# A change to a kernel

A Trainium2 kernel in raw Bass. Each change is traced through the code before it is run; then its result is given, and at the end why.

## The inputs

From the reference program:

~~~python
kernel_name = 'mk_adaln_d1_jaxref_r8_f4a0f6'
~~~

The reference program's inputs, by name, type and shape:

~~~text
L0_attn_x: float32 [2, 1024, 256]
L0_attn_Wq: float32 [256, 2048]
L0_attn_bq: float32 [2048]
L0_attn_Wk: float32 [256, 2048]
L0_attn_bk: float32 [2048]
L0_attn_Wv: float32 [256, 2048]
L0_attn_bv: float32 [2048]
L0_attn_Wo: float32 [2048, 256]
L0_attn_bo: float32 [256]
L0_ffn_wq_gate: int32 [704, 256]
L0_ffn_s_gate: float32 [704]
L0_ffn_wq_up: int32 [704, 256]
L0_ffn_s_up: float32 [704]
L0_ffn_wq_down: int32 [256, 704]
L0_ffn_s_down: float32 [256]
L0_c: float32 [2, 256]
L0_wmod: float32 [256, 1536]
~~~

## The kernel

This version passes the check below. Parts that the changes do not touch are left out, as marked.

~~~python
from contextlib import ExitStack
import numpy as np
import concourse.bass as bass
from concourse import mybir
F32 = mybir.dt.float32
F32R = mybir.dt.float32r
BF16 = mybir.dt.bfloat16
I32 = mybir.dt.int32
ALU = mybir.AluOpType
ACT = mybir.ActivationFunctionType
AX = mybir.AxisListType.X
P = 128
BATCH, SEQ, DIM = 2, 1024, 256
HEADS, DH = 16, 128
INNER = HEADS * DH
HID = 704
TOK = BATCH * SEQ
KT = DIM // P
NQ = SEQ // P
NTT = TOK // P
CH = 512
NCH = TOK // CH
HM = (HID + P - 1) // P
HLAST = HID - (HM - 1) * P
PAIRS = HEADS // 2
UNITS = 2 * BATCH
TILES = UNITS * NQ
EPS = 1e-5
SCALE = DH ** -0.5
WHOLE = 256.0
ZERO_POINT = 128.0
MASKED = -3.0e38
COL_BQ, COL_BK, COL_BV = 0, HEADS, 2 * HEADS
COL_C = 3 * HEADS
COL_SG = COL_C + BATCH * KT
COL_SU = COL_SG + HM
COL_SD = COL_SU + HM
NCOLS = COL_SD + KT
SROWS = NCOLS - COL_SG
MOD_SA, MOD_CA, MOD_SB, MOD_CB, MOD_GA, MOD_GB = (KT * j for j in range(6))
LATE_PAIRS = [(which, p) for p in range(HM // 2) for which in range(2)]
DOWN_PAIRS = HM // 2
GU = 8
GU_F32 = 4
MOMENTS_AT = {9: 3}
# ... lines 46 to 52 stand in the diff
P_BLOCKS = 18
T_GROUPS = [(t + 4) // 4 for t in ORDER]
T_FIRST = [sum(T_GROUPS[:s]) for s in range(NQ)]
T_UNIT = sum(T_GROUPS)
ALL_UNITS = PAIRS * UNITS
WQ, WK, WV, WO = range(4)
TENSOR_PLAN = """make:K0+ make:Q0+ scores:0 turn:6.0- turn:7.0- scores:1 scores:2 turn:7.1- make:P0- turn:0.0
        make:P1- scores:3 turn:1.0 make:W00- make:K1+ scores:4 turn:1.1 make:W01- turn:2.0 make:Q1+
        make:W10- scores:5 turn:3.0 make:W11- turn:3.1 make:V0 turn:4.0 scores:6 make:V1 turn:5.0 scores:7
        turn:5.1"""
SCALAR_PLAN = """out:K0+ exp:7- turn:6.0- exp:0 split:V out:Q0+ turn:7.0- turn:7.1- high:P0- turn:0.0 exp:1 exp:2
        high:P1- high:K0+ high:Q0+ turn:1.0 out:K1+ turn:1.1 split:K exp:3 turn:2.0 exp:4 out:Q1+ turn:3.0
        split:Q exp:5 turn:3.1 turn:4.0 high:V0 high:K1+ high:V1 turn:5.0 exp:6 split:O turn:5.1 high:Q1+"""
VECTOR_PLAN = """max:0 turn:6.0- turn:7.0- turn:7.1- max:1 low:P0- add:K0+ max:2 turn:0.0 add:Q0+ low:P1- max:3
        sum:W00- turn:1.0 max:4 sum:W01- turn:1.1 turn:2.0 sum:W10- max:5 turn:3.0 sum:W11- add:K1+ turn:3.1
        turn:4.0 max:6 low:V0 add:Q1+ low:V1 max:7 turn:5.0 turn:5.1"""
POOL_PLAN = """rotate:K0+ split:V rotate:Q0+ low:K0+ low:Q0+ rotate:K1+ split:K rotate:Q1+ split:Q low:K1+ low:Q1+
        split:O"""
PLANS_30 = {
    TENSOR_PLAN: """make:K0+ make:Q0+ scores:0 turn:6.0- turn:7.0- scores:1 scores:2 turn:7.1- make:P0- turn:0.0
        make:P1- scores:3 turn:1.0 make:W00- make:K1+ scores:4 turn:1.1 make:W01- turn:2.0 make:Q1+
        make:W10- scores:5 turn:3.0 make:W11- make:L0 turn:3.1 make:L1 turn:4.0 scores:6 make:L2 make:L3 turn:5.0 scores:7
        make:L4 turn:5.1 make:L5""",
    SCALAR_PLAN: """out:K0+ exp:7- turn:6.0- exp:0 out:Q0+ turn:7.0- turn:7.1- float:3 high:P0- turn:0.0 exp:1 exp:2
        high:P1- high:K0+ high:Q0+ turn:1.0 out:K1+ turn:1.1 exp:3 turn:2.0 exp:4 out:Q1+ turn:3.0
        exp:5 turn:3.1 out:L0 turn:4.0 out:L1 high:K1+ out:L2 turn:5.0 out:L3 exp:6 turn:5.1 out:L4 high:Q1+ out:L5""",
    VECTOR_PLAN: """largest:0 max:0 turn:6.0- turn:7.0- turn:7.1- max:1 low:P0- add:K0+ max:2 turn:0.0 add:Q0+ largest:1
        low:P1- max:3 sum:W00- turn:1.0 max:4 sum:W01- turn:1.1 turn:2.0 sum:W10- max:5 turn:3.0 sum:W11- add:K1+ turn:3.1
        turn:4.0 max:6 largest:2 add:Q1+ max:7 turn:5.0 turn:5.1"""}
PLANS_31 = {
    TENSOR_PLAN: """make:K0+ make:Q0+ scores:0 turn:6.0- turn:7.0- scores:1 scores:2 turn:7.1- make:P0- turn:0.0
        make:P1- scores:3 turn:1.0 make:W00- make:X scores:4 turn:1.1 make:W01- make:D0 turn:2.0
        make:W10- scores:5 turn:3.0 make:W11- turn:3.1 make:D1 turn:4.0 scores:6 make:D2 turn:5.0 scores:7 turn:5.1""",
    SCALAR_PLAN: """out:K0+ exp:7- turn:6.0- exp:0 out:Q0+ turn:7.0- turn:7.1- high:P0- turn:0.0 exp:1 exp:2
        high:P1- turn:1.0 turn:1.1 exp:3 out:D0 turn:2.0 exp:4 turn:3.0
        exp:5 normal:0 turn:3.1 out:D1 turn:4.0 normal:1 exp:6 normal:2 turn:5.0 out:D2 turn:5.1 normal:3""",
    VECTOR_PLAN: """max:0 turn:6.0- turn:7.0- turn:7.1- max:1 low:P0- max:2 turn:0.0 largest:3
        low:P1- max:3 sum:W00- turn:1.0 width:X max:4 sum:W01- turn:1.1 moments:0 turn:2.0 sum:W10- max:5 turn:3.0
        sum:W11- newton:0 turn:3.1 turn:4.0 max:6 max:7 turn:5.0 turn:5.1"""}
ENDING = {
    TENSOR_PLAN: """turn:6.0- make:H0 turn:7.0- make:H1 turn:7.1- make:P0- make:P1- ffn:0 make:W00- make:W01- ffn:1
# ... lines 94 to 101 stand in the diff
def unit_plan(plan, u):
    out = []
    last = {ALL_UNITS - 3: UNIT_29, ALL_UNITS - 2: PLANS_30, ALL_UNITS - 1: PLANS_31, ALL_UNITS: ENDING}
    plan = last.get(u, {}).get(plan, plan)
    for token in plan.split():
        what, name = token.rstrip("+-").split(":")
        v = u + {"+": 1, "-": -1}.get(token[-1], 0)
        if what == "split":
            which = "QKVO".index(name)
            n = v // UNITS + (which != WO)
            if v % UNITS == (0 if which == WO else 2) and n < PAIRS and v < ALL_UNITS:
# ... lines 113 to 119 stand in the diff
                out.append((what, v, ("qk", v, int(name[0] == "K"), int(name[1]))))
            elif v == ALL_UNITS and what in ("make", "out") and name[1] == "0":
                out.append((what, v, ("gate", "KQ".index(name[0]))))
        elif name[0] == "V":
            piece = ("v", 2 * (v // UNITS) + 1 + v % UNITS // 2, v % 2 * 2 + int(name[1]))
            if v >= 0 and piece[1] < 2 * PAIRS:
                out.append((what, v, piece))
        elif v == -1 and name[0] == "P":
            out.append((what, v, ("v", 0, 2 + int(name[1]))))
        elif 0 <= v < ALL_UNITS:
            if name[0] == "P":
                out.append((what, v, ("pv", v, int(name[1]))))
            elif name[0] == "W":
                out.append((what, v, ("wo", v, int(name[1]), int(name[2]))))
            else:
                out.append((what, v, tuple(int(x) for x in name.split("."))))
    return out
FIRST_QK = [("qk", 0, 1, 0), ("qk", 0, 0, 0), ("qk", 0, 1, 1), ("qk", 0, 0, 1)]
FIRST_V = [("v", 0, 0), ("v", 0, 1)]
BEFORE_LOOP = FIRST_QK + FIRST_V + [piece for what, _, piece in unit_plan(TENSOR_PLAN, 0) if what == "make"]
PIECES = FIRST_QK + FIRST_V + [piece for u in range(ALL_UNITS + 1) for what, _, piece in unit_plan(TENSOR_PLAN, u)
                               if what == "make"]
PIECE_AT = {piece: n for n, piece in enumerate(PIECES)}
RANK = {piece: sum(other[0] == piece[0] for other in PIECES[:n]) for piece, n in PIECE_AT.items()}
PER_PASS = {"qk": 4 * UNITS, "v": 2 * UNITS, "pv": 2 * UNITS, "wo": 4 * UNITS, "gate": 0, "late": 0, "down": 0, "h": 0, "width": 0}
PIECES_PER_PASS = sum(PER_PASS.values())
class Span:
    def __init__(self, first, last, i=None):
        self.i = i
        self.units = range(first, last) if i is None else range(first + UNITS, last + UNITS)
    def work(self, plan):
        return [x for u in self.units for x in unit_plan(plan, u)]
    def count(self, n, per_round):
        return n if self.i is None else self.i * per_round + (n - per_round)
    def pieces(self, piece):
        return self.count(PIECE_AT[piece] + 1, PIECES_PER_PASS)
    def rank(self, piece, more=0):
        return self.count(RANK[piece] + more, PER_PASS[piece[0]])
    def bank(self, piece):
        return PIECE_AT[piece] % 2
    def before(self, piece):
        n = PIECE_AT[piece]
        return PIECES[n - 2] if n >= 2 else None
    def tiles(self, u, step):
        return self.count(u * NQ + step, TILES)
    def passes(self, n):
        return self.count(n, 1)
    def groups(self, u, step, more=0):
        return self.count(u * T_UNIT + T_FIRST[step] + more, UNITS * T_UNIT)
def unit_batch(u):
    return u // 2 % BATCH
def build(nc, x, wq, bq, wk, bk, wv, bv, wo, bo, wq_gate, s_gate, wq_up, s_up, wq_down, s_down, c, wmod,
          cos, sin, out):
    with ExitStack() as ctx:
        def sem(name):
            return ctx.enter_context(nc.semaphore(name))
        base = (nc.sbuf_base + 31) // 32 * 32
        KB = 1024
        A_HTH, A_HTL, A_Y = 0, 16 * KB, 32 * KB
        A_QK, A_V, A_PT = 48 * KB, 80 * KB, 112 * KB
        A_W, A_ROPE, A_RAW, A_P, A_SMALL = 148 * KB, 172 * KB, 188 * KB, 194 * KB, 194 * KB + 512 * P_BLOCKS
# ... lines 181 to 191 left out
        y = at("y", A_Y, [P, NTT, DIM], F32)
# ... lines 193 to 200 left out
        wo_hi = at("wo_hi", A_WO, [P, 2, DIM], F32R)
        wo_lo = at("wo_lo", A_WO + 2 * KB, [P, 2, DIM], F32R)
# ... lines 203 to 209 left out
        wo_raw = at("wo_raw", A_RAW + 4 * KB, [P, 2, DIM], F32)
# ... lines 211 to 225 left out
        newton = small("newton", [P, NTT], F32)
# ... lines 227 to 230 left out
        x_in = at("x_in", A_QK, [P, NTT, DIM], F32)
        wmod_a = at("wmod_a", A_QK + 24 * KB, [P, KT, 4, DIM], F32)
        xn = at("xn", A_PT, [P, NTT, DIM], F32)
        h32 = at("h32", A_PT + 28 * KB, [P, 4, CH], F32)
        wmod_g = at("wmod_g", A_V + 8 * KB, [P, KT, 2, DIM], F32)
        wo_all = at("wo_all", A_Y, [P, HEADS, DIM], F32)
# ... lines 237 to 241 left out
        bo_wide = at("bo_wide", A_P + 1536, [P, DIM], F32)
        x2 = at("x2", A_QK, [P, NTT, DIM], F32)
        int_main = [at("int_gate", A_HTH, [P, 4, DIM], I32), at("int_up", A_HTH + 8 * KB, [P, 4, DIM], I32)]
        f_main = [at("f_gate", A_HTH, [P, 4, DIM], F32), at("f_up", A_HTH + 8 * KB, [P, 4, DIM], F32)]
        int_rest = at("int_rest", A_HTL, [P, 2, HM - 4, DIM], I32)
        f_rest = at("f_rest", A_HTL, [P, 2, HM - 4, DIM], F32)
# ... lines 248 to 251 left out
        wd_hi = at("wd_hi", A_W, [P, HM, DIM], F32R)
        wd_full = at("wd_full", A_QK + 16 * KB, [P, HM, DIM], F32)
        h2_32 = [at("h2_32a", A_HTH + 4 * KB, [P, 2, CH], F32), at("h2_32b", A_HTH + 12 * KB, [P, 2, CH], F32),
                 at("h2_32c", A_V + 8 * KB, [P, 2, CH], F32), at("h2_32d", A_V + 12 * KB, [P, 2, CH], F32)]
        g_row = [at("ga_row", A_V + 22 * KB, [P, BATCH, DIM], F32), at("gb_row", A_QK + 22 * KB, [P, BATCH, DIM], F32)]
        xn2 = [at("xn2_0", A_HTL + 4 * KB, [P, 4, DIM], F32), at("xn2_1", A_HTL + 12 * KB, [P, 4, DIM], F32),
               at("xn2_2", A_V + 24 * KB, [P, 4, DIM], F32), at("xn2_3", A_V + 28 * KB, [P, 4, DIM], F32)]
        gu = [at("gu_a", A_ROPE + 11 * KB, [P, 2, CH], F32), at("gu_b", A_PT + 32 * KB, [P, 2, CH], F32)]
# ... lines 260 to 267 left out
        largest = small("largest", [P, 7], F32)
        largest_rest, largest_last = largest[:, 2:4], largest[:, 4:6]
# ... lines 270 to 304 left out
        dve_chain = sem("dve_chain")
# ... lines 306 to 314 left out
        piece_made = sem("piece_made")
        y_added = sem("y_added")
# ... lines 317 to 329 left out
        g_ready = sem("g_ready")
        ints_ready = [sem(f"int_{x}_ready") for x in ("gate", "up", "rest", "down")]
        x2_in_ready = [sem(f"x2_in_ready{n}") for n in range(NCH)]
        x2_ready = sem("x2_ready")
# ... lines 334 to 358 left out
        wmod_t = wmod.rearrange("(k p) (j d) -> p k j d", p=P, d=DIM)
# ... lines 360 to 374 left out
        def gu_at(n, size):
            return gu[n % GU_F32 // 2][0:size, n % 2, :]
# ... lines 377 to 388 left out
        def _(sp):
# ... lines 390 to 397 left out
            def load_mod(j, part, done):
                sp.dma_start(wmod_a[:, :, j, :], wmod_t[:, :, part, :]).then_inc(done, 16)
# ... lines 400 to 414 left out
            def swap_halves(ps, piece):
# ... lines 416 to 418 left out
                half = DH // 2
                for a, b in ((0, half), (half, 0)):
                    sp.dma_start(dst[a:a + half, q, :], src[b:b + half, q, :])\
# ... lines 422 to 443 left out
            sp.dma_start(bo_wide[:, :], bo.rearrange("(a n) -> a n", a=1).broadcast_to([P, DIM]))\
# ... lines 445 to 449 left out
            for j, part in enumerate((2, 5)):
                sp.dma_start(wmod_g[:, :, j, :], wmod_t[:, :, part, :]).then_inc(wmod_b_ready, 16)
# ... lines 452 to 456 left out
            sp.wait_ge(piece_made, PIECE_AT[("qk", ALL_UNITS - 3, 0, 1)] + 1)
# ... lines 458 to 462 left out
            run(Span(ALL_UNITS - 3, ALL_UNITS - 2))
# ... lines 464 to 466 left out
            run(Span(ALL_UNITS - 2, ALL_UNITS - 1))
            def load_x2(n):
                sp.dma_start(x2[:, 4 * n:4 * n + 4, :], x_t[:, 4 * n:4 * n + 4, :]).then_inc(x2_in_ready[n], 16)
            sp.wait_ge(scores_ready, (ALL_UNITS - 1) * NQ)
            load_x2(0)
            load_x2(1)
            sp.wait_ge(scores_ready, ALL_UNITS * NQ)
# ... lines 474 to 480 left out
        def _(pool):
            pool.memset(s_rows[:, :], 0.0).then_inc(zeroed, 1)
            pool.memset(largest[:, :], 0.0).then_inc(largest_cleared, 1)
# ... lines 484 to 494 left out
            def rotate(ps, piece):
                q, chunk = RANK[piece] % 2, piece[3]
                pool.wait_ge(swapped_ready[q], ps.count((RANK[piece] - 4) // 2 * 32 + 32, PER_PASS["qk"] // 2 * 32))
                cs = slice(chunk * CH, chunk * CH + CH)
                pool.tensor_tensor(swapped[:, q, :], swapped[:, q, :], sin_sb[:, cs], ALU.mult)
                pool.tensor_tensor(straight[:, q, :], straight[:, q, :], cos_sb[:, cs], ALU.mult).then_inc(rotated, 1)
# ... lines 501 to 504 left out
                pool.tensor_tensor(lo, rope_buffers(piece)[0][:, RANK[piece] % 2, :], hi.bitcast(F32), ALU.subtract)\
                    .then_inc(qk_ready, 1)
            w_low(WK, 0)
            w_low(WQ, 0)
            w_low(WV, 0)
            pool.wait_ge(tables_ready, 32)
            for n, piece in enumerate(FIRST_QK):
                buf = rope_buffers(piece)[1][:, n % 2, :]
                pool.wait_ge(first_swapped[n], 32)
                pool.tensor_tensor(buf, buf, sin_sb[:, piece[3] * CH:piece[3] * CH + CH], ALU.mult).then_inc(rotated, 1)
            def run(ps):
                for what, x, piece in ps.work(POOL_PLAN):
                    if what == "rotate":
                        rotate(ps, piece)
                    elif what == "low":
                        qk_low(ps, piece)
                    else:
                        w_low(x, ps.passes(piece))
            run(Span(0, 1))
            with pool.Fori(0, LAST) as i:
                run(Span(1, 1 + UNITS, i))
            run(Span(1 + LAST * UNITS, ALL_UNITS + 1))
            def residual(n, half):
                part = (slice(None), slice(4 * n, 4 * n + 4), slice(None))
                if half == 0:
                    pool.wait_ge(x2_in_ready[n], 16)
                    pool.tensor_tensor(y[part], y[part], g_row[0][:, n // 2, None, :].broadcast_to([P, 4, DIM]), ALU.mult)\
                        .then_inc(pool_chain, 1)
                else:
                    pool.wait_ge(pool_chain, 3 + n)
                    pool.tensor_tensor(x2[part], x2[part], y[part], ALU.add).then_inc(x2_ready, 1)
            pool.wait_ge(g_ready, 1)
            pool.wait_ge(y_added, 1 + 4 * (ALL_UNITS - 2))
            for n in range(NCH // 2):
                residual(n, 0)
                residual(n, 1)
            def late_high(n):
                which, first, size = late_span(n)
                pool.wait_ge(late_full, n + 1)
                pool.tensor_copy(wg_hi[which][:, :, first:first + size], wg_full[which][:, :, first:first + size])\
                    .then_inc(late_ready, 1)
            def down_high(n):
                pool.wait_ge(down_full, n + 1)
                if n < DOWN_PAIRS - 1:
                    ins = pool.tensor_copy(wd_hi[:, 2 * n:2 * n + 2, :], wd_full[:, 2 * n:2 * n + 2, :])
                else:
                    pool.tensor_copy(wd_hi[:, 2 * n, :], wd_full[:, 2 * n, :])
                    ins = pool.tensor_copy(wd_hi[0:HLAST, 2 * n + 1, :], wd_full[0:HLAST, 2 * n + 1, :])
                ins.then_inc(down_ready, 1)
            def h2_low(n):
                pool.wait_ge(h2_hi_ready, n + 1)
                part = (slice(None), n % KT, slice(n // KT * CH, n // KT * CH + CH))
                pool.tensor_tensor(hT_lo[part], h2_at(n), hT_hi[part].bitcast(F32), ALU.subtract).then_inc(h2_ready, 1)
            for n in range(len(LATE_PAIRS)):
                late_high(n)
            down_high(0)
            h2_low(0)
# ... lines 562 to 579 stand in the diff
        @block.scalar
        def _(act):
            def w_high(j):
                raw, hi, _ = w_buffers[j]
                nc.scalar.activation(hi, raw, ACT.Copy).then_inc(w_hi_ready[j], 1)
            def qk_out(ps, piece):
                _, unit, which, _ = piece
                q = RANK[piece] % 2
                act.wait_ge(piece_made, ps.pieces(piece))
                if RANK[piece] >= 4:
                    act.wait_ge(qk_ready, ps.rank(piece, -1))
                act.nop(nofuse=True)
                head = ps.count(unit // UNITS * 2 + unit % 2, 2)
                bias = (bq_s if which == 0 else cols[:, COL_BK:COL_BK + HEADS])[:, bass.ds(head, 1)]
                nc.scalar.activation(rope_buffers(piece)[0][:, q, :], ps_r[:, ps.bank(piece), :], ACT.Identity, bias=bias,
                                     scale=SCALE if which == 0 else 1.0).then_inc(straight_ready, 1)
            def gate_out(ps, piece):
                act.wait_ge(piece_made, ps.pieces(piece))
                nc.scalar.activation(g_row[piece[1]][:, :, :],
                                     ps_r[:, ps.bank(piece), :].rearrange("p (b n) -> p b n", b=BATCH), ACT.Copy)\
                    .then_inc(g_ready, 1)
            def qk_high(ps, piece):
                _, unit, which, chunk = piece
                act.wait_ge(qk_sum, ps.rank(piece, 1))
                hi, _ = qk_at(unit % 2, which, chunk * CH, CH)
                nc.scalar.activation(hi, rope_buffers(piece)[0][:, RANK[piece] % 2, :], ACT.Copy).then_inc(qk_hi_ready, 1)
            def v_high(ps, piece):
                _, pb, j = piece
                act.wait_ge(piece_made, ps.pieces(piece))
                nc.scalar.activation(v_hi[:, pb % BATCH, 2 * j:2 * j + 2, :],
                                     ps_r[:, ps.bank(piece), :].rearrange("p (t n) -> p t n", t=2),
                                     ACT.Copy).then_inc(v_hi_ready, 1)
            def o_high(ps, piece):
                act.wait_ge(piece_made, ps.pieces(piece))
                nc.scalar.activation(o_hi[:, piece[2], :], ps_r[:, ps.bank(piece), :], ACT.Copy).then_inc(o_hi_ready, 1)
            def col_out(first, size, n):
                act.wait_ge(cols_turned, n)
                nc.scalar.activation(cols[:, first:first + size], ps_s[:, 0, COLS_BANK[n - 1]:COLS_BANK[n - 1] + size],
                                     ACT.Copy).then_inc(cols_ready, 1)
            def mod_out(n):
                act.wait_ge(mod_made, n + 1)
                first, last = ((MOD_SA, MOD_SB), (MOD_SB, MOD_GB + KT))[n]
                nc.scalar.activation(mod[:, first:last, :],
                                     ps_s[:, 1, CH * n:CH * n + (last - first) * BATCH].rearrange("p (j b) -> p j b", b=BATCH),
                                     ACT.Copy).then_inc(mod_ready, 1)
            def roots(n, tiles):
                act.wait_ge(var_ready, n)
                nc.scalar.activation(root[:, tiles], var[:, tiles], ACT.Sqrt).then_inc(root_ready, 1)
            def h_out(n):
                k, b = n % KT, n // KT // 2
                act.wait_ge(xn_turned, n + 1)
                if n >= 4:
                    act.wait_ge(hT_ready, n - 3)
                src, shift, gain = ps_t[:, n % 2, :], mod[:, k, b:b + 1], mod[:, KT + k, b:b + 1]
                nc.scalar.activation(h32[:, n % 4, :], src, ACT.Identity, bias=shift, scale=gain)
                nc.scalar.activation(hT_hi[:, k, n // KT * CH:n // KT * CH + CH], src, ACT.Identity, bias=shift,
                                     scale=gain).then_inc(hhi_ready, 1)
# ... lines 637 to 639 left out
            roots(1, slice(0, NTT // 2))
# ... lines 641 to 651 left out
            for n, piece in enumerate(FIRST_QK):
                qk_out(Span(0, 0), piece)
                if n == 2:
                    roots(2, slice(NTT // 2, NTT))
# ... lines 656 to 680 left out
            def to_float(which):
# ... lines 682 to 684 left out
                elif which == 2:
# ... lines 686 to 696 left out
            def down_out(ps, piece):
# ... lines 698 to 702 left out
                else:
                    nc.scalar.activation(wd_full[:, 2 * n, :], ps_r[:, bank, 0:DIM], ACT.Copy)
                    ins = nc.scalar.activation(wd_full[0:HLAST, 2 * n + 1, :], ps_r[0:HLAST, bank, DIM:2 * DIM], ACT.Copy)
                ins.then_inc(down_full, 1)
            def normal(t):
                act.wait_ge(rstd2_ready, t // 4 + 1)
                nc.scalar.activation(xn2[t // 4][:, t % 4, :], x2[:, t, :], ACT.Identity, bias=shift_x2[:, t:t + 1],
# ... lines 710 to 746 left out
            def do(ps, what, x, piece):
                if what == "exp":
                    exponentials(ps, x, *piece)
                elif what == "turn":
                    turn_out(ps, x, *piece)
                elif what == "split":
                    split_weights(ps, x, piece)
                elif what == "float":
                    to_float(*piece)
                elif what == "normal":
                    normal(*piece)
                elif what == "tanh":
                    gate_tanh(*piece)
                elif what == "gu":
                    gu_high(*piece)
                elif what == "out":
# ... lines 763 to 771 left out
            run(Span(1 + LAST * UNITS, ALL_UNITS + 1))
            for n in range(HM, NCH * HM):
                gate_tanh(n)
                gu_high(n - 1)
                if n in NORMAL_AT:
                    for t in range(4):
                        normal(4 * NORMAL_AT[n] + t)
                for j in TURN_AT.get(n, ()):
# ... lines 780 to 782 left out
        def _(dve):
            linked = [0]
            def link(ins):
                linked[0] += 1
                ins.then_inc(dve_chain, 1)
                dve.wait_ge(dve_chain, linked[0])
            norms = [0]
            def norm(src, dst, tiles, tile_ready, done):
                moments(src, tiles, tile_ready)
                reciprocal_roots(tiles)
                normalise(src, dst, tiles, done)
            def moments(src, tiles, tile_ready):
# ... lines 795 to 798 left out
                link(last)
                for t in tiles:
                    last = nc.vector.bn_aggr(mv[:, t, :], bn[:, t, :])
                link(last)
                part = slice(tiles[0], tiles[-1] + 1)
                nc.vector.tensor_scalar(var[:, part], mv[:, part, 1], EPS, None, ALU.add).then_inc(var_ready, 1)
            def reciprocal_roots(tiles):
                part = slice(tiles[0], tiles[-1] + 1)
                norms[0] += 1
                dve.wait_ge(root_ready, norms[0])
                link(nc.vector.reciprocal(rstd[:, part], root[:, part]))
                link(nc.vector.tensor_tensor(newton[:, part], rstd[:, part], rstd[:, part], ALU.mult))
                link(nc.vector.tensor_tensor(newton[:, part], newton[:, part], var[:, part], ALU.mult))
                link(nc.vector.tensor_scalar(newton[:, part], newton[:, part], -0.5, 1.5, ALU.mult, ALU.add))
                link(nc.vector.tensor_tensor(rstd[:, part], rstd[:, part], newton[:, part], ALU.mult))
            def normalise(src, dst, tiles, done):
                for t in tiles:
                    ins = nc.vector.tensor_scalar(dst(t), src[:, t, :], mv[:, t, 0:1], rstd[:, t:t + 1],
                                                  ALU.subtract, ALU.mult)
# ... lines 818 to 820 left out
            link(nc.vector.scalar_tensor_tensor(silu_c[:, :], tanh_c[:, :], 1.0, cols[:, COL_C:COL_SG], ALU.add, ALU.mult))
            nc.vector.tensor_scalar(silu_c[:, :], silu_c[:, :], 0.5, None, ALU.mult).then_inc(silu_ready, 1)
            norm(x_in, lambda t: xn[:, t, :], range(NTT // 2), lambda n: dve.wait_ge(x_ready[n], 16), xn_ready)
            def gains(n):
                part = (slice(None), slice((MOD_CA, MOD_CB)[n], (MOD_CA, MOD_CB)[n] + KT), slice(None))
                dve.wait_ge(mod_ready, n + 1)
                nc.vector.tensor_scalar(mod[part], mod[part], 1.0, None, ALU.add).then_inc(gain_ready, 1)
            gains(0)
            dve.wait_ge(cols_ready, 2)
            nc.vector.tensor_scalar(bq_s[:, :], cols[:, COL_BQ:COL_BQ + HEADS], SCALE, None, ALU.mult).then_inc(bq_ready, 1)
            def h_low(n):
                dve.wait_ge(hhi_ready, n + 1)
                part = (slice(None), n % KT, slice(n // KT * CH, n // KT * CH + CH))
                nc.vector.tensor_tensor(hT_lo[part], h32[:, n % 4, :], hT_hi[part].bitcast(F32), ALU.subtract)\
# ... lines 835 to 838 left out
            def qk_add(ps, piece):
# ... lines 840 to 842 left out
                nc.vector.tensor_tensor(here[:, q, :], here[:, q, :], there[:, q, :], ALU.add).then_inc(qk_sum, 1)
            def v_low(ps, piece):
                _, pb, j = piece
                dve.wait_ge(v_hi_ready, ps.rank(piece, 1))
                part = (slice(None), pb % BATCH, slice(2 * j, 2 * j + 2), slice(None))
                nc.vector.tensor_tensor(v_lo[part], ps_r[:, ps.bank(piece), :].rearrange("p (t n) -> p t n", t=2),
                                        v_hi[part].bitcast(F32), ALU.subtract).then_inc(v_ready, 1)
# ... lines 850 to 854 left out
            def cosine(n):
                buf = rope_buffers(FIRST_QK[n])[0][:, n % 2, :]
                dve.wait_ge(first_swapped[n], 32)
                link(nc.vector.tensor_tensor(buf, buf, cos_sb[:, FIRST_QK[n][3] * CH:FIRST_QK[n][3] * CH + CH], ALU.mult))
# ... lines 859 to 864 left out
            dve.wait_ge(tables_ready, 32)
            cosine(0)
            cosine(1)
            qk_add(Span(0, 0), FIRST_QK[0])
            for piece in FIRST_V:
                v_low(Span(0, 0), piece)
            cosine(2)
            qk_add(Span(0, 0), FIRST_QK[1])
            first_low(0)
            cosine(3)
            qk_add(Span(0, 0), FIRST_QK[2])
            first_low(1)
            dve.wait_ge(wo_all_ready, 32)
            dve.wait_ge(attn_bias_made, 1)
            nc.vector.tensor_tensor(y[:, 0, :], ps_s[:, 0, CH:CH + DIM], bo_wide[:, :], ALU.add)\
                .then_inc(attn_bias_ready, 1)
            h_low(GROUPS4 // 2)
            qk_add(Span(0, 0), FIRST_QK[3])
            first_low(2)
            h_low(GROUPS4 // 2 + 1)
            first_low(3)
            for n in range(GROUPS4 // 2 + 2, GROUPS4):
                h_low(n)
            dve.wait_ge(attn_bias_ready, 1)
            nc.vector.tensor_copy(y[:, 1:NTT, :], y[:, 0, None, :].broadcast_to([P, NTT - 1, DIM])).then_inc(y_added, 1)
            dve.wait_ge(mask_ready, 1)
            gains(1)
            dve.wait_ge(cols_ready, 3)
            nc.vector.tensor_scalar(half_sg[:, :], cols[:, COL_SG:COL_SG + HM], 0.5, None, ALU.mult)
            nc.vector.scalar_tensor_tensor(half_sgu[:, :], cols[:, COL_SU:COL_SU + HM], 0.5, cols[:, COL_SG:COL_SG + HM],
                                           ALU.mult, ALU.mult)
            gates, scaled = mod[:, MOD_GA:MOD_GB + KT, :], mod[:, MOD_GB:MOD_GB + KT, :]
            nc.vector.tensor_scalar(sign[:, :, :], gates, 0.0, 2.0, ALU.is_ge, ALU.mult)
            link(nc.vector.scalar_tensor_tensor(magnitude[:, :, :], gates, -1.0, gates, ALU.mult, ALU.max))
            link(nc.vector.tensor_scalar(magnitude[:, :, :], magnitude[:, :, :], 0.25, None, ALU.max))
            link(nc.vector.scalar_tensor_tensor(gates, sign[:, :, :], -1.0, magnitude[:, :, :], ALU.add, ALU.mult))
            nc.vector.tensor_tensor(scaled, scaled, cols[:, COL_SD:COL_SD + KT, None].broadcast_to([P, KT, BATCH]),
                                    ALU.mult).then_inc(gates_ready, 1)
            def turn_low(ps, u, step, j):
                t = ORDER[step]
                k0, k1 = groups_of(t)[j]
                dve.wait_ge(pT_hi_ready, ps.groups(u, step, j + 1))
                nc.vector.tensor_tensor(
                    turned_at(t, k0, k1)(pT_lo),
                    ps_t[:, (T_FIRST[step] + j) % 2, 0:(k1 - k0) * P].rearrange("p (k q) -> p k q", q=P),
                    turned_at(t, k0, k1)(pT_hi).bitcast(F32), ALU.subtract).then_inc(pT_ready, 1)
            def wo_add(ps, piece):
                _, u, chunk, j = piece
                if j == 0:
                    nc.vector.reciprocal(inv_sum[:, u % 2, 4 * chunk:4 * chunk + 4],
                                         row_sum[:, u % 2, 4 * chunk:4 * chunk + 4]).then_inc(inv_ready, 1)
                    dve.wait_ge(inv_ready, ps.count(RANK[piece] // 2 + 1, PER_PASS["wo"] // 2))
                dve.wait_ge(piece_made, ps.pieces(piece))
                for s in range(2):
                    t = 4 * chunk + 2 * j + s
                    tt = unit_batch(u) * NQ + t
                    ins = nc.vector.scalar_tensor_tensor(
# ... lines 922 to 927 stand in the diff
                for t in tiles:
                    last = nc.vector.bn_stats(bn[:, t, :], x2[:, t, :])
                link(last)
                for t in tiles:
                    last = nc.vector.bn_aggr(mv[:, t, :], bn[:, t, :])
                link(last)
                part = slice(tiles[0], tiles[-1] + 1)
                link(nc.vector.tensor_scalar(var[:, part], mv[:, part, 1], EPS, None, ALU.add))
            def x2_roots(n):
                part = slice(4 * n, 4 * n + 4)
                root_of = guess[:, part].bitcast(F32)
                link(nc.vector.tensor_scalar(guess[:, part], var[:, part].bitcast(I32), 1, None, ALU.arith_shift_right))
                link(nc.vector.tensor_scalar(guess[:, part], guess[:, part], -1.0, float(0x5f3759df), ALU.mult, ALU.add))
                for step in range(3):
                    link(nc.vector.scalar_tensor_tensor(newton[:, part], root_of, -0.5, root_of, ALU.mult, ALU.mult))
                    link(nc.vector.tensor_tensor(newton[:, part], newton[:, part], var[:, part], ALU.mult))
                    link(nc.vector.scalar_tensor_tensor(rstd[:, part] if step == 2 else root_of, newton[:, part], 1.5, root_of,
                                                        ALU.add, ALU.mult))
                nc.vector.scalar_tensor_tensor(shift_x2[:, part], mv[:, part, 0], -1.0, rstd[:, part], ALU.mult, ALU.mult)\
                    .then_inc(rstd2_ready, 1)
            def row_max(ps, u, step):
                t = ORDER[step]
                dve.wait_ge(scores_ready, ps.tiles(u, step + 1))
                dve.nop(nofuse=True)
                n_keys = (t + 1) * P
                rows = ps_s[:, step % 2, 0:n_keys]
                nc.vector.tensor_tensor_reduce(rows, rows, mask_wide[:, SEQ - n_keys:SEQ], -1.0, -MASKED, ALU.add, ALU.min,
                                               accum_out=neg_max[:, t:t + 1]).then_inc(max_ready, 1)
            def weights_max(which):
                dve.wait_ge(largest_cleared, 1)
                dve.wait_ge(wf_ready[which], 1)
                if which < 2:
                    nc.vector.tensor_reduce(largest[:, which:which + 1], f_main[which][:, :, :].rearrange("p m d -> p (m d)"),
                                            AX, ALU.max, apply_absolute_value=True)
                elif which == 2:
                    nc.vector.tensor_reduce(largest_rest[:, :], f_rest[:, :, 0, :], AX, ALU.max, apply_absolute_value=True)
                    nc.vector.tensor_reduce(largest_last[0:HLAST, :], f_rest[0:HLAST, :, 1, :], AX, ALU.max,
                                            apply_absolute_value=True)
                else:
                    link(nc.vector.tensor_reduce(largest[:, 6:7], f_down[:, :, :].rearrange("p k h -> p (k h)"), AX, ALU.max,
                                                 apply_absolute_value=True))
                    nc.vector.tensor_reduce(largest_of[:, :], largest[:, :], AX, ALU.max).then_inc(largest_ready, 1)
            def weights_width(ps, piece):
                dve.wait_ge(piece_made, ps.pieces(piece))
                link(nc.vector.tensor_reduce(largest_all[:, :], ps_r[0:1, ps.bank(piece), 0:P], AX, ALU.max))
                nc.vector.tensor_scalar(wide[:, :], largest_all[:, :], WHOLE, None, ALU.is_gt).then_inc(wide_ready, 1)
            def gate_times_up(n):
                m = n % HM
                size = P if m < HM - 1 else HLAST
                dve.wait_ge(tanh_g_ready, n + 1)
                link(nc.vector.scalar_tensor_tensor(silu_g[0:size, n % 2, :], tanh_g[0:size, n % 2, :], 1.0,
                                                    ps_s[0:size, n % 2, 0:CH], ALU.add, ALU.mult))
                dve.wait_ge(up_made, n + 1)
                if n >= GU_F32:
                    dve.wait_ge(gu_split, n - GU_F32 + 1)
                nc.vector.scalar_tensor_tensor(gu_at(n, size), ps_s[0:size, n % 2, CH:2 * CH],
                                               half_sgu[0:size, m:m + 1], silu_g[0:size, n % 2, :], ALU.mult, ALU.mult)\
                    .then_inc(gu_ready, 1)
            def do(ps, what, x, piece):
                if what == "max":
                    row_max(ps, x, *piece)
                elif what == "largest":
                    weights_max(*piece)
                elif what == "turn":
                    turn_low(ps, x, *piece)
                elif what == "moments":
# ... lines 994 to 999 stand in the diff
                    gate_times_up(*piece)
                else:
                    {"qk": qk_add, "v": v_low, "pv": o_low, "wo": wo_add}[piece[0]](ps, piece)
            def run(ps):
                for work in ps.work(VECTOR_PLAN):
                    do(ps, *work)
            run(Span(0, 1))
            with dve.Fori(0, LAST) as i:
                run(Span(1, 1 + UNITS, i))
            run(Span(1 + LAST * UNITS, ALL_UNITS + 1))
            def finish(first, size, src):
                part = (slice(None), slice(first, first + size), slice(None))
                link(nc.vector.tensor_tensor(src, src, g_row[1][:, first // NQ, None, :].broadcast_to([P, size, DIM]), ALU.mult))
                ins = nc.vector.tensor_tensor(y[part], src, x2[part], ALU.add)
                ins.then_inc(out_ready, size)
            for n in range(HM, NCH * HM):
                m = n % HM
                gate_times_up(n)
                if n in MOMENTS_AT:
                    x2_moments(MOMENTS_AT[n])
                if n in NEWTON_AT:
                    x2_roots(NEWTON_AT[n])
                if m in (1, 2):
                    j = n // HM * 2 - 2 + m - 1
                    dve.wait_ge(g_ready, 2)
                    dve.wait_ge(down_made, j + 1)
                    finish(2 * j, 2, ps_r[:, j % 2, :].rearrange("p (t n) -> p t n", t=2))
            for j in range(4):
                dve.wait_ge(down_made, (NCH - 1) * 2 + j + 1)
                finish(NTT - 4 + j, 1, (ps_r, ps_t)[j // 2][:, j % 2, None, 0:DIM])
        @block.tensor
        def _(pe):
            def three(out, stationary, moving, first, last):
                (shi, slo), (mhi, mlo) = stationary, moving
                nc.tensor.matmul(out, shi, mhi, start=first, stop=False)
                nc.tensor.matmul(out, shi, mlo, start=False, stop=False)
                return nc.tensor.matmul(out, slo, mhi, start=False, stop=last)
            def two(out, stationary, moving, first, last):
                (shi, slo), (mhi, mlo) = stationary, moving
                nc.tensor.matmul(out, shi, mhi, start=first, stop=False)
                if mlo is None:
                    return nc.tensor.matmul(out, slo, mhi, start=False, stop=last)
                return nc.tensor.matmul(out, shi, mlo, start=False, stop=last)
            def wait_bank(ps, piece):
                old = ps.before(piece)
                if old is None:
                    return
                if old[0] == "qk":
                    pe.wait_ge(straight_ready, ps.rank(old, 1))
                elif old[0] == "v":
                    pe.wait_ge(v_ready, ps.rank(old, 1))
                elif old[0] == "pv":
                    pe.wait_ge(o_ready, ps.rank(old, 1))
                elif old[0] == "gate":
                    pe.wait_ge(g_ready, ps.rank(old, 1))
                elif old[0] == "late":
                    pe.wait_ge(late_full, old[1] + 1)
                elif old[0] == "down":
                    pe.wait_ge(down_full, old[1] + 1)
                elif old[0] == "h":
                    pe.wait_ge(h2_hi_ready, old[1] + 1)
                elif old[0] == "width":
                    pe.wait_ge(wide_ready, 1)
                else:
                    pe.wait_ge(y_added, ps.rank(old, 2))
# ... lines 1065 to 1068 left out
            def make(ps, piece):
# ... lines 1070 to 1078 left out
                elif piece[0] == "v":
# ... lines 1080 to 1087 left out
                elif piece[0] == "pv":
# ... lines 1089 to 1101 left out
                elif piece[0] == "late":
# ... lines 1103 to 1110 left out
                elif piece[0] == "down":
                    pe.wait_ge(wf_ready[3], 1)
                    for m in (2 * piece[1], 2 * piece[1] + 1):
                        size = P if m < HM - 1 else HLAST
                        for k in range(KT):
                            at_ = m % 2 * DIM + k * P
                            ins = nc.tensor.transpose(dst[0:size, at_:at_ + P], f_down[:, k, m * P:m * P + size], ident[:, :])
                elif piece[0] == "width":
                    pe.wait_ge(largest_ready, 1)
                    ins = nc.tensor.transpose(dst[0:1, 0:P], largest_of[:, :], ident[:, :])
                elif piece[0] == "h":
# ... lines 1122 to 1125 left out
                elif piece[0] == "gate":
                    pe.wait_ge(gates_ready, 1)
                    for b in range(BATCH):
                        for k in range(KT):
                            column = mod[:, (MOD_GA, MOD_GB)[piece[1]] + k, b:b + 1]
                            ins = nc.tensor.matmul(dst[:, b * DIM + k * P:b * DIM + k * P + P],
                                                   column.broadcast_to([P, P]), ident[:, :], start=True, stop=True)
                else:
# ... lines 1134 to 1138 left out
                    for s in range(2):
                        q0 = (2 * j + s) * P
                        ins = three(dst[:, s * DIM:s * DIM + DIM],
# ... lines 1142 to 1144 left out
            def scores(ps, u, step):
# ... lines 1146 to 1149 left out
                elif u * NQ + step == 1:
# ... lines 1151 to 1160 left out
            def turn(ps, u, step, j):
# ... lines 1162 to 1217 left out
            for h in range(HEADS):
                ins = nc.tensor.matmul(ps_s[:, 0, CH:CH + DIM], cols[:, COL_BV + h:COL_BV + h + 1].broadcast_to([P, P]),
# ... lines 1220 to 1227 left out
            def do(ps, what, x, piece):
                if what == "scores":
                    scores(ps, x, *piece)
                elif what == "turn":
                    turn(ps, x, *piece)
# ... lines 1233 to 1239 left out
            pe.wait_ge(v_ready, sum(piece[0] == "v" for piece in BEFORE_LOOP))
            pe.wait_ge(straight_ready, sum(piece[0] == "qk" for piece in BEFORE_LOOP))
            with pe.Fori(0, LAST) as i:
                run(Span(1, 1 + UNITS, i))
            run(Span(1 + LAST * UNITS, ALL_UNITS))
# ... lines 1245 to 1252 left out
            def down(n, j, wide_weights):
                pe.wait_ge(gu_split, n * HM + HM)
                if n == 0:
                    pe.wait_ge(y_added, 1 + 4 * ALL_UNITS)
# ... lines 1257 to 1259 left out
                for s in range(2):
                    for m in range(HM):
                        ins = down_part(ps_r[:, j, s * DIM:s * DIM + DIM], 2 * j + s, n, m, wide_weights)
# ... lines 1263 to 1272 left out
            def gate_up(n, wide_weights):
# ... lines 1274 to 1279 left out
                if n < 2:
                    pe.wait_ge(exp_ready, (ALL_UNITS - 1) * NQ + 7 + n)
# ... lines 1282 to 1294 left out
            def chunks(wide_weights):
                ending = Span(ALL_UNITS, ALL_UNITS + 1)
                for what, x, piece in ending.work(TENSOR_PLAN):
                    if what == "ffn":
# ... lines 1299 to 1301 left out
                for n in range(HM, NCH * HM):
                    chunk, m = divmod(n, HM)
                    gate_up(n, wide_weights)
                    for j in TURN_AT.get(n, ()):
# ... lines 1306 to 1312 left out
                outs = [ps[:, j, 0:DIM] for ps in (ps_r, ps_t) for j in range(2)]
# ... lines 1314 to 1334 left out
def kernel(**inputs):
# ... lines 1336 to 1344 left out
    out = nc.dram_tensor("out_0", (BATCH, SEQ, DIM), F32, kind="ExternalOutput").ap()
# ... lines 1346 to 1348 left out
~~~

## The check

Each version is built for the chip and then run in the instruction-level simulator with its race detector on. The run must end, and the outputs must be finite and agree with the reference within bounds. A version can fail by a data race, a semaphore race, a deadlock, NaN or inf, wrong values, a read of memory that it has not written, or a refusal by the build. The simulator fills memory that was never written with NaN and refuses most reads of bytes that still belong to an earlier tile.

## Change 1, to the kernel above

~~~diff
--- before.py
+++ after.py
@@ -46,7 +46,6 @@
 NEWTON_AT = {6: 2, 11: 3}
 NORMAL_AT = {8: 2, 13: 3}
 TURN_AT = {9: (4,), 10: (5,), 14: (6,), 15: (7,)}
-RESIDUAL_AT = {1: ((2, 0), (2, 1)), 6: ((3, 0),), 7: ((3, 1),)}
 OUT_TILES = [(2 * n, 2) for n in range(NTT // 2 - 2)] + [(n, 1) for n in range(NTT - 4, NTT)]
 ORDER = [0, 7, 1, 6, 2, 5, 3, 4]
 P_AT = [0, 1, 9, 11, 0, 3, 9, 13]
@@ -94,8 +93,8 @@
         make:W10- make:W11- ffn:2 ffn:3 make:H2 ffn:4 make:H3 ffn:5""",
     SCALAR_PLAN: """exp:7- turn:6.0- turn:7.0- turn:7.1- out:H0 out:H1 high:P0- normal:4 normal:5 normal:6 normal:7 high:P1- tanh:0
         tanh:1 gu:0 tanh:2 gu:1 tanh:3 gu:2 out:H2 tanh:4 gu:3 out:H3 tanh:5 gu:4""",
-    VECTOR_PLAN: """moments:1 turn:6.0- turn:7.0- turn:7.1- newton:1 low:P0- low:P1- ffn:0 sum:W00- sum:W01- ffn:1
-        sum:W10- sum:W11- ffn:2 ffn:3 ffn:4 moments:2 ffn:5"""}
+    VECTOR_PLAN: """moments:1 turn:6.0- turn:7.0- turn:7.1- newton:1 low:P0- low:P1- ffn:0 sum:W00- sum:W01- residual:2 ffn:1
+        sum:W10- sum:W11- ffn:2 residual:3 ffn:3 ffn:4 moments:2 ffn:5"""}
 UNIT_29 = {SCALAR_PLAN: """out:K0+ exp:7- turn:6.0- exp:0 out:Q0+ turn:7.0- turn:7.1- high:P0- turn:0.0 exp:1 float:0 exp:2
         high:P1- high:K0+ high:Q0+ turn:1.0 float:1 out:K1+ turn:1.1 exp:3 turn:2.0 exp:4 out:Q1+ float:2 turn:3.0
         exp:5 turn:3.1 turn:4.0 high:V0 high:K1+ high:V1 turn:5.0 exp:6 turn:5.1 high:Q1+"""}
@@ -113,7 +112,7 @@
                 out.append((what, which, n))
         elif name[0] in "LDHX":
             out.append((what, v, ({"L": "late", "D": "down", "H": "h", "X": "width"}[name[0]], int(name[1:] or 0))))
-        elif what in ("float", "largest", "moments", "newton", "normal", "ffn", "tanh", "gu"):
+        elif what in ("float", "largest", "moments", "newton", "normal", "ffn", "tanh", "gu", "residual"):
             out.append((what, v, (int(name),)))
         elif name[0] in "KQ":
             if 1 <= v < ALL_UNITS:
@@ -562,18 +561,12 @@
             down_high(1)
             h2_low(1)
             down_high(2)
-            def residual_of(n, half):
-                if half == 0:
-                    pool.wait_ge(y_added, 1 + 4 * (ALL_UNITS - 1) + 2 * (n - 1))
-                residual(n, half)
             for n in range(NCH * HM):
                 size = P if n % HM < HM - 1 else HLAST
                 for j in ((2, 3) if n == 3 else TURN_AT.get(n - 1, ())):
                     h2_low(j)
                 if n in NEWTON_AT:
                     pool.wait_ge(rstd2_ready, NEWTON_AT[n] + 1)
-                for part in RESIDUAL_AT.get(n, ()):
-                    residual_of(*part)
                 pool.wait_ge(gu_hi_ready, n + 1)
                 pool.tensor_tensor(gu_lo[0:size, n % GU, :], gu_at(n, size), gu_hi[0:size, n % GU, :].bitcast(F32),
                                    ALU.subtract).then_inc(gu_split, 1)
@@ -922,6 +915,13 @@
                         y[:, tt, :], ps_r[:, ps.bank(piece), s * DIM:s * DIM + DIM], inv_sum[:, u % 2, t:t + 1],
                         y[:, tt, :], ALU.mult, ALU.add)
                 ins.then_inc(y_added, 1)
+            def x2_residual(n):
+                part = (slice(None), slice(4 * n, 4 * n + 4), slice(None))
+                dve.wait_ge(x2_in_ready[n], 16)
+                dve.wait_ge(g_ready, 1)
+                dve.wait_ge(x2_ready, n)
+                link(nc.vector.tensor_tensor(y[part], y[part], g_row[0][:, n // 2, None, :].broadcast_to([P, 4, DIM]), ALU.mult))
+                nc.vector.tensor_tensor(x2[part], x2[part], y[part], ALU.add).then_inc(x2_ready, 1)
             def x2_moments(n):
                 tiles = range(4 * n, 4 * n + 4)
                 dve.wait_ge(x2_ready, n + 1)
@@ -994,6 +994,8 @@
                     x2_moments(*piece)
                 elif what == "newton":
                     x2_roots(*piece)
+                elif what == "residual":
+                    x2_residual(*piece)
                 elif what == "width":
                     weights_width(ps, piece)
                 elif what == "ffn":
~~~

### Trace

1. Hunks in order.
- `RESIDUAL_AT` is removed; it scheduled Pool's residuals for n=2 and n=3.
- `ENDING`'s `VECTOR_PLAN` gains `residual:2` after `sum:W01-` and `residual:3` after `ffn:2`.
- `unit_plan` accepts the token "residual", giving the tuple `(int(name),)`.
- Pool loses `residual_of` with its `y_added` wait, and the two calls in the `gu_lo` loop.
- DVE gains `x2_residual(n)`, which touches y, x2, `g_row[0]`, and semaphores `x2_in_ready`, `g_ready`, `x2_ready`, `dve_chain`.
- DVE's `do` dispatches "residual" to it.

2. Token parsing. `residual:2` has what="residual", name="2". The name's first letter is a digit, so the `LDHX` branch does not take it, and the edited tuple does, before the `KQ` test. `do` calls `x2_residual(*piece)` with n=2. `PIECES` collects only `make` tokens, so piece numbering is unchanged. The name resolves.

3. Waits that went with the removed block. For half 0, Pool waited `y_added >= 1 + 4 * (ALL_UNITS - 1) + 2 * (n - 1)`. `ALL_UNITS` is 8·4=32, so n=2 gave 1+124+2=127 and n=3 gave 129. It also waited `x2_in_ready[n]`, then used `pool_chain >= 3 + n` between multiply and add. The new function keeps `x2_in_ready[n]`, replaces the chain with `link`, and adds `g_ready >= 1` and `x2_ready >= n`. It has no `y_added` wait.

4. What 127 stood for. y_added gets 1 from the broadcast copy and 4 per unit from `wo_add`, so 125 after units 0..30. In `ENDING`, u=32 and `W00-` means v=31. `unit_batch(31)` is 15 % 2 = 1, so W00 writes y tiles 8 and 9 (count 126), W01 tiles 10 and 11 (127), W10 tiles 12 and 13 (128), W11 tiles 14 and 15 (129). `residual:2` covers tiles 8..11 and `residual:3` covers 12..15. The data are the right ones in program order.

5. Is program order enough on DVE for y? The sequence is: W01's last `scalar_tensor_tensor` into `y[:, 11, :]` with `.then_inc(y_added, 1)`; three waits; then `tensor_tensor(y[part], y[part], g_row...)` reading tiles 8..11. The Trainium skill's VectorE page states that the drain between DVE ops does not make a same-engine read-after-write safe; a tail of a just-written tile was read stale without a semaphore. So a wait that implies W01's completion is needed.

6. Does one of the three waits imply it?
- `x2_in_ready[2] >= 16` is a DMA load of x2. The visible gate before the later part of SP's ending is `scores_ready, ALL_UNITS * NQ`; the load lines for n=2 are left out, but the load signals x2 bytes, and nothing printed ties it to W01's y add.
- `g_ready >= 1` comes from ScalarE's `gate_out` of `K0+` in unit 31, long before.
- `x2_ready >= 2` comes from Pool's residuals 0 and 1, whose gate is `y_added >= 1 + 4*30 = 121`, six counts short of 127.
None of these follows the W01 add. All three can already be met when W01 issues, so they delay nothing.

7. Does `link` close it? `link(ins)` increments `dve_chain` on `ins` and waits after it. The wait belonging to the multiply comes after the multiply has read y. The preceding link is in `ffn:0`, before the W adds. W00's own self-wait, `inv_ready`, covers the reciprocal and precedes the adds. W01 has j=1, so it has none. The `piece_made` wait of W01 precedes its add. There is therefore no synchronisation between the add and the multiply: read-after-write and write-after-write on tile 11 at least, and tile 10 alike.

8. Does the rest of the code treat such a pair as needing a wait? DVE waits `attn_bias_ready`, its own increment, before copying `y[:, 0]`; it waits `inv_ready`, its own increment, before using `inv_sum`; `finish` links its multiply before the add. These are pairs of the same shape, each with a wait, agreeing with step 5.

9. `residual:3`. W10 and W11 write tiles 12..15, then `ffn:2` runs `gate_times_up(2)`, whose first op is linked. That link waits for an op issued after the W11 add on a strict FIFO engine; whether that covers the earlier add's completion is a weaker argument, but it is at least a wait in between. n=2 has no such op.

10. Semaphore race on `x2_ready`? Pool adds 2 and DVE then adds one at n=2 only after `x2_ready >= 2`, and one at n=3 after 3. `x2_moments(1)` waits 2, `moments(2)` waits 3, `moments(3)` waits 4. Each threshold has one possible set of increments, so this closes by `dve.wait_ge(x2_ready, n)`.

11. Deadlock? DVE at residual 2 needs Pool's two residuals. Pool waits 121 of `y_added`, reached in unit 29's adds, and `g_ready` and x2 loads 0 and 1, gated by scores of unit 30. PE's scores precede the ending and need nothing from residual 2. `x2_moments(2)` comes after both residuals. No cycle appears in printed lines.

12. Operands. y and x2 are fp32 SBUF, and `g_row[0][:, 1, None, :]` broadcast to [P, 4, DIM] gives the same [P, 4, 256] shape Pool used. DVE allows two SBUF inputs starting at partition 0. `ga_row` occupies A_V+22 KB to 24 KB, below `xn2_2` at 24 KB. The x2 add after `link` sees the finished multiply, and later moments wait on `x2_ready`. Pool's remaining `pool_chain` thresholds 3 and 4 serve n=0 and 1; its other users are left out.

13. Weighing. The first fault met is in `residual:2`: y tiles written by W01 are read and rewritten by the very next DVE op with nothing ordering them, the removed 127 wait having no replacement. It is present on every schedule, since nothing orders the two instructions. The forecast is a data race on y reported by the detector; values might well come out right otherwise.

Verdict before the run: it fails with a data race (chance of passing: 6 in 100).

### Result

The version failed with a data race.

~~~text
RaceCondition: Single-core race (core 0)
READ(y_51) without proper synchronization with prior op WRITE(y_51) which is DVE instruction #1606, but this READ is only synchronized with DVE instructions through #1605.
Prior Instruction I-3010 : DVE TensorScalarPtr wait:S[piece_made]>=395 out=[dt.float32@y_51_set+2048:[[4096, 128], [1, 256]]] in=[dt.float32@ps_r_set:[[1024, 128], [1, 256]], dt.float32@inv_sum_88_set+8:[[16, 128], [1, 1]], dt.float32@y_51_set+2048:[[4096, 128], [1, 256]]] op0=AluOpType.mult reverse0=False op1=AluOpType.add reverse1=False apply_transpose=False is_tensor_scalar_addr=False is_scalar_tensor_tensor=True is_tensor_tensor_scan=False negate_second_output=False 
Current Instruction I-3018 : DVE TensorTensor wait:S[x2_ready]>=2 out=[dt.float32@y_51_set+2048:[[4096, 128], [1, 1024]]] in=[dt.float32@y_51_set+2048:[[4096, 128], [1, 1024]], dt.float32@ga_row_120_set+256:[[512, 128], [0, 4], [1, 256]]] op=AluOpType.mult  update:S[dve_chain]++1
~~~

## Trying a fix

Steps 4 to 7 found this. I-3010 writes `y` at +2048, tile 8, in `W00`; I-3018 is the multiply of `residual:2` over tiles 8 to 11. Its `x2_ready` wait orders nothing after #1605. The removed thresholds 127 and 129 can return; one line also serves `residual:3`.

~~~diff
--- before.py
+++ after.py
@@ -917,4 +917,5 @@
                 ins.then_inc(y_added, 1)
             def x2_residual(n):
+                dve.wait_ge(y_added, 1 + 4 * (ALL_UNITS - 1) + 2 * (n - 1))
                 part = (slice(None), slice(4 * n, 4 * n + 4), slice(None))
                 dve.wait_ge(x2_in_ready[n], 16)
~~~

At `residual:2` the adds already issued bring `y_added` to 127, and at `residual:3` to 129, so the waits must be met and they cover tiles 8 to 15. Every later increment of `y_added` is issued behind the wait. The new wait adds no cycle between engines. What remains is a second fault in left-out lines, such as the loads of `x2` or a buffer ordering that leaned on Pool's removed work; a pass is likely. Chance of passing: 90 in 100.

The patched version passed the check.

The pass confirms that the wait on `y_added` closes the reported race, and the patch cures it while both residuals stay on DVE; the patched version was not run on a chip. The one line also waits for 129 at `residual:3`; no run tested whether that tile group needs it beside the link in `ffn:2`. Nothing of the change is given up. The forecast's remaining risk in left-out lines did not show in the check.

## Why change 1 failed

The deciding rule is the Trainium skill's, from its VectorE page: the drain between DVE ops does not make a same-engine read-after-write safe without a semaphore. Before the change, Pool's `residual_of` protected these lines by its wait on `y_added`.

The skill also says that one intervening DVE op removes the measured staleness. Three adds follow the tile 8 add, while tile 11's is directly before the multiply, so harm on a chip is unclear (not run).

The trace in hindsight. The forecast was right. Steps 3 to 7 decided it, and they hold. Step 1's "two calls" is a miscount: the removed loop has one call line, which `RESIDUAL_AT` ran four times. Step 7 stopped at "tile 11 at least, and tile 10 alike"; tile 8, from W00, was uncovered for the same reason. Step 13 likewise named W01's adjacent add as the first fault met; the message names W00's add to tile 8, which three other adds separate from the multiply. Step 6 noted left-out load lines; the result settles that the three waits did not order tile 8. On step 9's doubt about `residual:3`, the first run stopped earlier, and the patched version waits there for 129, so the link was never tested alone.

To carry over. When work moves from one engine onto the engine that produces its input, check that the removed cross-engine wait is replaced by one that implies the producing op has completed, such as a wait on the semaphore it increments: on DVE, program order alone does not make a read of a just-written tile safe.
